# A change to a kernel

A Trainium2 kernel in raw Bass. Each change is traced through the code before it is run; then its result is given, and at the end why.

## The inputs

From the reference program:

~~~python
kernel_name = 'mk_decoder_postln_d1_seqx_r4_5ae26f'
~~~

The reference program's inputs, by name, type and shape:

~~~text
x: float32 [16, 112, 256]
ctx_768: float32 [16, 375, 192]
L0_attn_Wq: float32 [256, 256]
L0_attn_Wk: float32 [256, 64]
L0_attn_Wv: float32 [256, 64]
L0_attn_Wo: float32 [256, 256]
L0_xattn_Wq: float32 [256, 1024]
L0_xattn_Wk: float32 [192, 1024]
L0_xattn_Wv: float32 [192, 1024]
L0_xattn_Wout: float32 [1024, 256]
L0_xattn_bout: float32 [256]
L0_ffn_W1: float32 [1024, 256]
L0_ffn_b1: float32 [1024]
L0_ffn_W2: float32 [256, 1024]
L0_ffn_b2: float32 [256]
~~~

## The kernel

This version passes the check below. Parts that the changes do not touch are left out, as marked.

~~~python
from contextlib import ExitStack
import concourse.bass as bass
from concourse import mybir
F32 = mybir.dt.float32
F16 = mybir.dt.float16
ALU = mybir.AluOpType
ACT = mybir.ActivationFunctionType
AX = mybir.AxisListType
P = 128
NB, T, D = 16, 112, 256
NT = NB * T
NH_S, NG, DH_S = 16, 4, 16
NJ = NH_S // NG
DPAD = 32
SC, CD = 375, 192
NKEY = NB * SC
NH, DH = 8, 128
INNER = NH * DH
FF = 4 * D
LN_EPS = 1e-5
WSCALE = 32.0
NKT = -(-NKEY // P)
LAST_KEYS = NKEY - (NKT - 1) * P
NKP = NKT * P
GT = 4
NGRP = -(-NKT // GT)
QB = 256
NQB = NT // QB
QT = QB // P
KC = GT * P
QC = 448
# ... lines 32 to 38 stand in the diff
LIFT = 5.545177444479562 / SIM_SCALE
WA_Q, WA_K, WA_V = 0, NJ * P, NJ * P + P
WA_N = WA_V + NG * DH_S
CH = 1000
W12 = D * FF // P
WP = W12 // 4
NBLK = NH * NQB
NF_ALL = NBLK * NGRP
# ... lines 47 to 50 left out
MAIN_G = 9
MAIN_T = MAIN_G * GT
NW = 12
def build(nc, xT, x, WA, Wo, ctxT, Wq, Wk, Wv, Wout, bout, W1T, b1, W2T, b2, o_dram, out):
    with ExitStack() as top:
        base = -(-nc.sbuf_base // 32) * 32
        SBUF = nc.sbuf_usable_end // 32 * 32 - base
        top.enter_context(nc.sbuf_tensor("slab", [P, SBUF // 4], F32))
        def at(off, name, shape, dt):
            return nc.alloc_sbuf_tensor_at(name, shape, dt, offset=base + off)
# ... lines 61 to 88 stand in the diff
        b2_b, bout_b = [at(CTX + 8192 + 1024 * i, n, [P, D], F32) for i, n in enumerate(("b2_b", "bout_b"))]
        wall = at(WREG, "wall", [P, NH, NW, DH], F16)
        wpack = [wall[:, i, :, :] for i in range(2)]
        raw = [at(o, f"raw{r}", [P, NH, DH], F32)
               for r, o in enumerate((VREG, VREG + 4096, WREG, RING, RING + 4096))]
        NRAW = len(raw)
        wout_hi, wout_lo = [at(VREG + 8192 + i * 4096, n, [P, NH, D], F16) for i, n in enumerate(("wout_hi", "wout_lo"))]
        w_dram = nc.dram_tensor("w_scratch", (NH, P, NW * DH), F16, kind="Internal").ap()
        t_dram = nc.dram_tensor("t_scratch", (4, P, W12), F16, kind="Internal").ap()
        res = at(RING + 12 * 4096, "res", [T, NB, D], F32)
# ... lines 99 to 104 left out
        def chain(eng, s):
            n = [0]
            def run(ins):
                n[0] += 1
                ins.then_inc(s, 1)
# ... lines 110 to 114 left out
        wa_hi = at(KREG + 19968, "wa_hi", [P, 2, WA_N], F16)
        stage = [at(VREG + r * 8192, f"stage{r}", [P, 2, INNER], F32) for r in range(2)]
        prob = [at(o, f"prob{i}", [T, 2, NJ, T], F32)
                for i, o in enumerate((VREG + 16384, VREG + 19968, EREG + 12000))]
        qs = at(RING, "qs", [P, NJ, NTP], F16)
        kb_hi = at(RING + 4 * NTP * 2, "kb_hi", [P, NG, NTP], F16)
        kc_hi, kc_lo = [at(RING + (8 + i) * NTP * 2, n, [P, NTP], F16) for i, n in enumerate(("kc_hi", "kc_lo"))]
        vs = at(EREG, "vs", [T, (NB * NG * 2 + 1) * DH_S], F32)
# ... lines 123 to 133 stand in the diff
        w2_32 = at(VREG2 + 8192, "w2_32", [P, W12], F32)
# ... lines 135 to 142 stand in the diff
        s_tsave = sem("a_late_saved")
        SUMS = {6: 1, 7: 0}
        assert VREG + 23552 <= QREG and RING + 12 * NTP * 2 <= RING + 43392 and NTP * 24 <= 43392
        s_x, s_wa, s_wo, s_res = [sem(f"a_x{c}") for c in range(NQC)], sem("a_wa"), sem("a_wo"), sem("a_res")
        s_xh, s_xa, s_xs = sem("a_xh"), sem("a_xa"), sem("a_xs")
        s_stage = [sem(f"a_stage{r}") for r in range(2)]
        s_staged = sem("a_staged")
        s_const, s_g, s_prep, s_zero, s_split = sem("a_const"), sem("a_g"), sem("a_prep"), sem("a_zero"), sem("a_split")
# ... lines 151 to 155 left out
        (h_s, h_mx, h_st, h_exp, h_av, h_rd, h_nrm, h_wop, h_add, h_bn) = [
            sem("h_" + n) for n in ("s", "mx", "st", "exp", "av", "rd", "nrm", "wop", "add", "bn")]
# ... lines 158 to 162 left out
        START = {b: [("k", b - 2)] for b in range(2, NB - 2)}
# ... lines 164 to 169 left out
        def halves(n, src):
            return [(lambda st: st[:, 0, 0:n], src[0:P]), (lambda st: st[0:64, 1, 0:n], src[P:CD]),
                    (lambda st: st[64:P, 1, 0:n], src[P:CD])]
        tasks = [[(lambda st: st[:, :, 0:INNER], Wq.rearrange("(k p) n -> p k n", p=P))],
                 halves(INNER, Wk), halves(INNER, Wv)]
        tasks += [halves(CH, ctxT[:, c * CH:(c + 1) * CH]) for c in range(NKEY // CH)]
        def maxima_bank(u):
            return 6 if u < 2 else 0
        def values_bank(i):
            return (5, 7)[i]
        def batch_tokens(b, n=T):
            return slice(b * T, b * T + n)
# ... lines 182 to 188 stand in the diff
        e_hi = [at(EREG + i * 2048, f"e_hi{i}", [P, GT * QB], F16) for i in range(NEH)]
# ... lines 190 to 199 stand in the diff
         s_init) = [
            sem("b_" + n) for n in ("qk", "kept", "max", "sub", "hi", "exp", "cast", "lo", "av", "fold",
                                    "bc", "den", "oev", "olo", "od", "init")]
        s_side, s_half, s_free = sem("b_side"), sem("b_half"), sem("b_free")
        s_turned, s_row = sem("b_turned"), sem("b_row")
        def tiles_of(s):
            return NKT % GT if s == LAST_S else GT
        def cols_of(s):
            return tiles_of(s) * QB
# ... lines 209 to 216 left out
        def side_of(n, s):
            h, qb = n // NQB, n % NQB
            if n == -2:
                return ("v", s - 8, 0) if s >= 8 else None
            if s == 10 and (n < 0 or qb not in (4, 5)):
                return ("q", n + 3, (n + 3) // NQB) if n + 3 < NBLK else None
            if s == 6 and n >= 0 and qb in (5, 6):
                return ("q", n + 2, (n + 2) // NQB) if n + 2 < NBLK else None
# ... lines 225 to 234 left out
            return ("k", K_NEXT[qb - 4][s], h + 1) if s in K_NEXT[qb - 4] else None
        def behind(n, s):
            return 0 <= n < NBLK - NQB and (n % NQB, s) in ((4, 10), (5, 0), (5, 1), (5, 4), (5, 10), (6, 1), (6, 4))
        def ahead_of(n, s):
            return s == 6 and n >= 0 and n % NQB in (5, 6) and side_of(n, s) is not None
        ORDER = [(n, s) for n in range(-2, NBLK) for s in range(NGRP) if (n, s) >= (-2, NGRP - LEAD % NGRP)]
        SIDES = [(n, s, side_of(n, s)) for n, s in ORDER if side_of(n, s) is not None]
        DONE = {task: i + 1 for i, (n, s, task) in enumerate(SIDES)}
# ... lines 243 to 248 stand in the diff
            return v_tail[:, (g - MAIN_G) * GT:(g - MAIN_G) * GT + tiles_of(g), :]
        def steps():
            return [(f, f // NGRP, f % NGRP) for f in range(-LEAD, NF_ALL)]
        TAIL = NF_ALL - 15
        O_TURN = {3 * i: i for i in range(5)}
        BIASED = {6 + 2 * i: i for i in range(5)}
        O_PROJECT = {3 * i + 3 + x: (i, range(*w)) for i in range(4) for x, w in enumerate(((0, 3), (3, 6), (6, 8)))}
        NTL, NF = NT // P, FF // P
        FIRST = (0, 4, 8, 12, NTL)
        w1t = w12t[:, 0:W12].rearrange("p (k n) -> p k n", k=2)
        w2t = w12t[:, W12:2 * W12].rearrange("p (k n) -> p k n", k=NF)
        oT_hi = [at(KREG + 14336 + 2048 * r, f"oT_hi{r}", [P, NH, P], F16) for r in range(2)]
        oT_lo = [at(KREG + 18432 + 2048 * r, f"oT_lo{r}", [P, NH, P], F16) for r in range(2)]
        ident2 = at(WREG + 4096, "ident2", [P, P], F32)
        s_ident2 = sem("t_ident2")
        norm2 = [at(o, f"norm2_{r}", [P, D], F32) for r, o in enumerate((QREG, QREG + 1024, RUN, RUN + 1024))]
        h32 = [at(RING + 8192 + 2048 * r, f"h32_{r}", [P, 4 * P], F32) for r in range(3)]
        hT_hi = [at(RING + 14336 + 8192 * r, f"hT_hi{r}", [P, NF, 4 * P], F16) for r in range(2)]
        hT_lo = [at(RING + 30720 + 8192 * r, f"hT_lo{r}", [P, NF, 4 * P], F16) for r in range(2)]
# ... lines 268 to 294 left out
        with nc.Block() as block:
            @block.tensor
            def _(pe):
                def scores(f, past, more_sides, s, qpar):
                    if f >= 2 and (f - 2) % NGRP == 0:
                        pe.wait_ge(s_kept, past * NQB * NGRP + (f - 1))
                    elif f >= 2:
                        pe.wait_ge(s_max, past * NQB * (NGRP - 1) + maxima_before(f - 2))
                    n, head = f // NGRP, f // NGRP // NQB
                    made = [DONE["q", n, head]] if s == 0 and n >= 2 else []
                    made += [DONE["k", s, head]] if n % NQB == 0 and n > 0 else []
                    if made:
                        pe.wait_ge(s_free, more_sides + max(made))
                    for i in range(tiles_of(s)):
                        keys = slice((s * GT + i) * P, (s * GT + i + 1) * P)
                        for n, (k, q) in enumerate(((k_hi, q_hi), (k_hi, q_lo), (k_lo, q_hi))):
                            mm = pe.matmul(psum[:, 2 * (f % 2) + i // 2, (i % 2) * QB:(i % 2 + 1) * QB],
                                           lhsT=k[:, keys], rhs=q[:, qpar, :], start=(n == 0), stop=(n == 2))
                    mm.then_inc(s_qk, 1)
                def attend(f, more, more_sides):
# ... lines 315 to 317 left out
                    elif f % 2:
# ... lines 319 to 322 left out
                    n, h = f // NGRP, f // NGRP // NQB
                    if n % NQB == 0:
                        pe.wait_ge(s_free, more_sides + DONE["v", s, h])
                    v_f = v_of(h, s)
                    for i in range(tiles_of(s)):
                        tile = s * GT + i
                        last_tile = tile == NKT - 1
                        keys = slice(0, LAST_KEYS if last_tile else P)
                        for t in range(QT):
                            cols = slice(i * QB + t * P, i * QB + (t + 1) * P)
                            out_t = psum[:, 4 + n % 2, O_AT[t]:O_AT[t] + OW]
                            if t == 0:
                                pe.matmul(psum[:, 4 + n % 2, 0:VW], lhsT=e_hi_f[keys, cols], rhs=v_f[keys, i, 0:VW],
                                          start=(s == 0 and i == 0), stop=False)
                            else:
                                pe.matmul(out_t, lhsT=e_hi_f[keys, cols], rhs=v_f[keys, i, V_SUM],
                                          start=False, stop=False)
                                pe.matmul(out_t[:, 0:DH], lhsT=e_hi_f[keys, cols], rhs=v_f[keys, i, V_LO],
                                          start=False, stop=False)
                            mm = pe.matmul(out_t, lhsT=e_lo_f[keys, cols], rhs=v_f[keys, i, V_SUM],
                                           start=False, stop=last_tile and t == QT - 1)
                    mm.then_inc(s_av, 1)
                def chunk_products(c, j, pairs, first, last):
                    cols = slice(c * QC, (c + 1) * QC)
                    w = slice(WA_Q + j * P, WA_Q + (j + 1) * P)
                    for n, (k, (wt, xt)) in enumerate([(k, p) for p in pairs for k in range(2)]):
                        mm = pe.matmul(psum[:, j, 0:QC], lhsT=wt[:, k, w], rhs=xt[:, k, cols],
                                       start=first and n == 0, stop=last and n == 2 * len(pairs) - 1)
                    return mm
# ... lines 352 to 366 left out
                def project_chunk(c):
                    pe.wait_ge(s_xs, c + 1)
                    for j in rows_of(c):
                        pe.wait_ge(s_pl, (c - 1) * 5 + rows_of(c - 1).index(j) + 1)
                        chunk_products(c, j, [(wa_hi, yT_hi), (wa_hi, yT_lo), (wa_lo, yT_hi)], True,
                                       True).then_inc(s_pj, 1)
                def project_values(half):
                    if half == 1:
                        pe.wait_ge(h_mx, 2)
                    for i in range(8):
                        for n, (k, wt, xt) in enumerate([(k, wt, xt) for k in range(2) for wt, xt in (
                                (wa_hi, yT_hi), (wa_hi, yT_lo), (wa_lo, yT_hi))]):
                            mm = pe.matmul(psum[0:T, values_bank(half), i * 64:(i + 1) * 64],
                                           lhsT=xt[:, k, batch_tokens(8 * half + i)],
                                           rhs=wt[:, k, WA_V:WA_N], start=(n == 0), stop=(n == 5))
                    mm.then_inc(s_vj, 1)
                def self_scores(b, r):
# ... lines 384 to 386 left out
                    for jj in range(2):
                        mm = pe.matmul(psum[:, maxima_bank(u) + jj, 0:NG * T].rearrange("p (g t) -> p g t", g=NG),
                                       lhsT=qs[:, 2 * r + jj, batch_tokens(b, P)], rhs=kb_hi[:, :, batch_tokens(b)],
                                       start=True, stop=True)
                    mm.then_inc(h_s, 1)
                def scores_turned(b, r):
# ... lines 393 to 395 left out
                    for n, kc in enumerate((kc_hi, kc_lo)):
                        for gg in range(2):
                            g = 2 * r + gg
                            of = slice(g * DPAD, (g + 1) * DPAD)
                            pe.matmul(psum[:, 2 + gg, 0:NJ * T].rearrange("p (j t) -> p j t", j=NJ),
# ... lines 401 to 403 left out
                    for gg in range(2):
                        for j in range(NJ):
                            col = (j % 2) * NG + 2 * r + gg
                            mm = pe.matmul(psum[:, 2 + gg, j * T:(j + 1) * T],
                                           lhsT=mx[b % 2][:, j // 2, col:col + 1].broadcast_to([T, P]),
                                           rhs=neg16[:, :], start=False, stop=(j == NJ - 1))
                    mm.then_inc(h_st, 1)
                def weighted_v(b):
                    pe.wait_ge(h_exp, 2 * b + 2)
                    pe.wait_ge(*(h_nrm, b) if b else (s_v, 2))
                    for half in range(2):
                        for jp in range(2):
                            for g in range(NG):
                                i = ((b * NG + g) * 2 + 1 - jp) * DH_S
                                lhsT = vs[:, i:i + 2 * DH_S] if half == 0 else \
                                    ones48[:, (1 - jp) * DH_S:(3 - jp) * DH_S]
                                w = prob[(2 * b + g // 2) % 3][:, g % 2, :, :].rearrange(
                                    "p (jj jp) t -> p jp jj t", jp=2)[:, jp]
                                mm = pe.matmul(psum[g * DPAD:(g + 1) * DPAD, 4, half * 2 * T:(half + 1) * 2 * T]
                                               .rearrange("p (jj t) -> p jj t", jj=2), lhsT=lhsT, rhs=w,
                                               start=(jp == 0), stop=(jp == 1), tile_position=(0, g * DPAD))
                    mm.then_inc(h_av, 1)
                def project(b):
                    pe.wait_ge(h_nrm, b + 1)
                    if b:
                        pe.wait_ge(h_add, b)
                    for jj in range(2):
                        mm = pe.matmul(psum[0:T, 5, 0:D], lhsT=attT[:, jj, :], rhs=wo32[jj][:, :],
                                       start=(jj == 0), stop=(jj == 1))
                    mm.then_inc(h_wop, 1)
                def norm_transposes(b):
# ... lines 435 to 437 left out
                    for k in range(2):
                        mm = pe.transpose(psum[:, 6, k * T:(k + 1) * T], res[:, b, k * P:(k + 1) * P],
                                          ident[0:T, 0:T])
                    mm.then_inc(l_t, 1)
                def key_product(bank, h, c):
                    whi, wlo, wshi, wslo = [wpack[h % 2][:, 4 + j, :] for j in range(4)]
                    n = cols_of_keys(c)
                    for x, (w, y) in enumerate(((whi, ctx_hi), (whi, ctx_lo), (wlo, ctx_hi),
                                                (wshi, ctx_s), (wslo, ctx_s))):
                        mm = pe.matmul(psum[:, bank, 0:n], lhsT=w, rhs=y[:, c * KC:c * KC + n],
                                       start=(x == 0), stop=(x == 4))
                    return mm
                def value_product(bank, h, g):
                    whi, wlo, wshi, wslo = [wpack[h % 2][:, 8 + j, :] for j in range(4)]
                    for i in range(tiles_of(g)):
                        keys = slice((g * GT + i) * P, (g * GT + i + 1) * P)
                        for x, (y, w) in enumerate(((ctx_hi, whi), (ctx_hi, wlo), (ctx_lo, whi),
                                                    (ctx_s, wshi), (ctx_s, wslo))):
                            mm = pe.matmul(psum[:, bank, i * DH:(i + 1) * DH], lhsT=y[:, keys], rhs=w,
                                           start=(x == 0), stop=(x == 4))
                    return mm
                def query_product(bank, h, q0):
                    for x, (k, w, y) in enumerate([(k, w, y) for k in range(2) for w, y in (
                            (0, yT_hi), (0, yT_lo), (2, yT_hi))]):
                        mm = pe.matmul(psum[:, bank, 0:QB], lhsT=wpack[h % 2][:, w + k, :],
                                       rhs=y[:, k, q0:q0 + QB], start=(x == 0), stop=(x == 5))
                    return mm
                def cols_of_keys(c):
                    return tiles_of(c) * P
                def start_task(b, x):
                    what, index = START[b][x]
                    number = start_number(b, x)
                    if number:
                        pe.wait_ge(st_free, number)
                    if what == "k":
                        pe.wait_ge(s_staged, 3 + min(-(-(index + 1) * KC // CH), NKEY // CH))
                        key_product(7, 0, index).then_inc(st_full, 1)
                    else:
                        pe.wait_ge(l_lo, -(-(index + 1) * QB // T))
                        query_product(7, 0, index * QB).then_inc(st_full, 1)
                def self_attention():
# ... lines 479 to 489 left out
                    for b in range(NB):
# ... lines 491 to 498 left out
                        if b + 1 < NB:
# ... lines 500 to 502 left out
                        if b == 8:
                            pe.wait_ge(s_abs, 9)
                            pe.matmul(psum[:, 6, 0:8], lhsT=ones[:, :], rhs=sum_p[:, :],
                                      start=True, stop=True).then_inc(s_total, 1)
                        scores_turned(b, 1)
                        if b + 1 < NB:
# ... lines 509 to 513 left out
                        if b in START:
                            start_task(b, 0)
                        if b:
                            project(b - 1)
                        if norms:
                            norm_transposes(norms[1])
                        if b in START and len(START[b]) > 1:
                            start_task(b, 1)
# ... lines 522 to 536 stand in the diff
                    if n >= 0:
                        pe.wait_ge(s_sub, n_at * NGRP + NGRP)
                    for t in range(QT):
                        mm = pe.matmul(psum[:, 6, t * P:(t + 1) * P],
                                       lhsT=row_max[:, t:t + 1].broadcast_to([P, P]), rhs=ident16[:, :],
                                       start=True, stop=True)
                    mm.then_inc(s_bc, 1)
                def o_transposes(i):
# ... lines 545 to 550 left out
                    for h in range(NH):
                        mm = pe.transpose(psum[:, h // 4, (h % 4) * P:(h % 4 + 1) * P], raw[i % NRAW][:, h, :],
                                          ident2[:, :])
                    mm.then_inc(t_tr, 1)
                def o_project(i, heads=range(NH)):
                    p = i // 2
                    if heads[0] == 0:
                        pe.wait_ge(t_lo, i + 1)
                        if i == 0:
                            pe.wait_ge(s_free, len(SIDES))
                            pe.wait_ge(s_late, 48)
                        elif i == 6:
                            pe.wait_ge(s_sub, NF_ALL)
                        elif i % 2 == 0 and p >= 4:
                            pe.wait_ge(t_add, p)
                    for h in heads:
                        for n, (o, w) in enumerate(((oT_hi, wout_hi), (oT_hi, wout_lo), (oT_lo, wout_hi))):
                            mm = pe.matmul(psum[:, bank_of_projection(p), (i % 2) * D:(i % 2 + 1) * D],
                                           lhsT=o[i % 2][:, h, :], rhs=w[:, h, :],
                                           start=(h == 0 and n == 0), stop=(h == NH - 1 and n == 2))
                    if heads[-1] == NH - 1:
                        mm.then_inc(t_wp, 1)
                def n_transposes(p):
# ... lines 574 to 579 left out
                    for r in range(2):
                        for k in range(2):
                            mm = pe.transpose(psum[:, 5, k * 2 * P + r * P:k * 2 * P + (r + 1) * P],
                                              norm2[(2 * p + r) % 4][:, k * P:(k + 1) * P], ident2[:, :])
                    mm.then_inc(t_nt, 1)
                def up(c, turns):
                    pe.wait_ge(t_yl, pairs_before(c + 1))
                    n_cols = columns(c)
                    for f in turns:
# ... lines 589 to 591 left out
                        for n, (k, y) in enumerate([(k, y) for k in range(2) for y in (yT_hi, yT_lo)]):
                            mm = pe.matmul(psum[:, 2 + turn % 3, 0:n_cols], lhsT=w1t[:, k, f * P:(f + 1) * P],
                                           rhs=y[:, k, FIRST[c] * P:FIRST[c] * P + n_cols],
                                           start=(n == 0), stop=(n == 3))
                        mm.then_inc(t_f1, 1)
                def down(p, tiles_of_pair=(0, 1)):
# ... lines 598 to 600 left out
                    elif p == 5:
                        pe.wait_ge(t_add, 7)
                    elif p == 6:
                        pe.wait_ge(t_add2, 5)
                    elif tiles_of_pair[0] == 0:
                        pe.wait_ge(t_add2, p)
                    for r in tiles_of_pair:
                        cols = slice((2 * p + r - FIRST[c]) * P, (2 * p + r - FIRST[c] + 1) * P)
                        for n, (f, y) in enumerate([(f, y) for f in range(NF) for y in (hT_hi, hT_lo)]):
                            if r == 0 and y is hT_hi:
                                pe.wait_ge(t_hl, c * NF + f + 1)
                            mm = pe.matmul(output_of(2 * p + r), lhsT=y[c % 2][:, f, cols], rhs=w2t[:, f, :],
                                           start=(n == 0), stop=(n == 2 * NF - 1))
                        if r == 1 or p == 6:
                            mm.then_inc(t_f2, 1)
                def step(n, s, past=0):
                    n_at = n + past * NQB
                    number = side_number(n, s) + past * HEAD_SIDES
                    ahead = s + LEAD
                    target, ts = n + ahead // NGRP, ahead % NGRP
                    if ahead_of(n, s):
                        side(n, s, past, number)
# ... lines 623 to 625 left out
                    if task is not None and not behind(n, s) and not ahead_of(n, s):
                        side(n, s, past, number)
                    if n >= 0:
                        if s == 0 and n >= 2:
                            pe.wait_ge(s_olo, n_at - 1)
                        attend(n * NGRP + s, past * NQB * NGRP, past * HEAD_SIDES)
                    if task is not None and behind(n, s):
                        side(n, s, past, number)
# ... lines 634 to 646 left out
                for i, (f, n, s) in enumerate(steps()[0:LEAD]):
                    if i < 2:
                        pe.wait_ge((h_mx, h_exp)[i], 2 * NB)
                    if (n, s) == (-1, 10):
                        pe.wait_ge(l_lo, NB)
                    step(n, s)
                    if i == 0:
                        project(NB - 1)
# ... lines 655 to 657 left out
                blocks(0, 2 * NQB)
                with pe.Fori(0, NH // 2 - 2) as pairs:
                    blocks(2 * NQB, 4 * NQB, pairs * 2)
                blocks((NH - 2) * NQB, NBLK)
# ... lines 662 to 700 left out
            def _(a):
                def keep_scores(f):
# ... lines 703 to 706 left out
                    elif f == 12:
# ... lines 708 to 710 left out
                def exp_half(f):
# ... lines 712 to 714 left out
                        a.wait_ge(s_av, f - NEH + 1)
                    a.activation(e_hi[f % NEH][:, 0:n], ring[:, f % SLOTS, 0:n], ACT.Exp,
                                 scale=SIM_SCALE).then_inc(s_hi, 1)
                def exp_full(f):
                    slot = ring[:, f % SLOTS, 0:cols_of(f % NGRP)]
                    a.wait_ge(s_sub, f + 1)
                    if f % 2 == 0:
                        a.wait_ge(s_hi, f // 2 + 1)
# ... lines 723 to 740 stand in the diff
                    if n > 0:
                        a.wait_ge(s_od, n * 16)
                    for t in range(QT):
                        a.activation(o_buf[:, t, :], psum[:, 4 + n % 2, O_AT[t]:O_AT[t] + DH], ACT.Copy,
                                     scale=o_den[:, t:t + 1]).then_inc(s_oev, 1)
                def split_weights():
                    a.wait_ge(s_wa, 16)
                    for k in range(2):
                        a.activation(wa_hi[:, k, 0:WA_V].rearrange("p (m u d) -> p m u d", u=2, d=DH_S),
                                     wa32[:, k, 0:WA_V].rearrange("p (m e) -> p m e", e=DPAD)[:, :, 0:DH_S]
                                     .unsqueeze(2).broadcast_to([P, NJ * NG + NG, 2, DH_S]),
                                     ACT.Copy, scale=WSCALE).then_inc(s_split, 1)
                    a.activation(wa_hi[:, :, WA_V:WA_N], wa32[:, :, WA_V:WA_N], ACT.Copy,
                                 scale=WSCALE).then_inc(s_split, 1)
                def high_x(c):
                    cols = slice(c * QC, (c + 1) * QC)
                    a.wait_ge(s_x[c], 16)
                    a.activation(yT_hi[:, :, cols], x32[:, :, cols], ACT.Copy).then_inc(s_xa, 1)
                def evacuate_chunk(c):
                    cols = slice(c * QC, (c + 1) * QC)
                    a.wait_ge(s_pj, c * 5 + 1)
                    a.activation(kc_hi[:, cols], psum[:, NJ, 0:QC], ACT.Copy, scale=1 / WSCALE).then_inc(s_ph, 1)
                    a.wait_ge(s_ph, c * 5 + 1)
                    for g in range(NG):
                        of = slice(g * DPAD, (g + 1) * DPAD)
                        a.activation(kb_hi[of, g, cols], kc_hi[of, cols], ACT.Copy).then_inc(s_kd, 1)
                    for i, j in enumerate(rows_of(c)[1:]):
                        a.wait_ge(s_pj, c * 5 + i + 2)
                        a.activation(qs[:, j, cols], psum[:, j, 0:QC], ACT.Copy,
                                     scale=low_rows[:, 0:1]).then_inc(s_ph, 1)
                def exp_weights(b, r):
# ... lines 772 to 775 left out
                    a.activation(prob[u % 3][:, :, :, :].rearrange("p g j t -> p g (j t)"), psum[0:T, 2:4, 0:NJ * T],
                                 ACT.Exp, scale=DH_S ** -0.5).then_inc(h_exp, 1)
                def roots(i):
                    of = rstd[:, 4 * i:4 * i + 4]
                    a.wait_ge(s_agg, 6 * i + 5)
                    a.activation(of, of, ACT.Sqrt).then_inc(s_sq, 1)
                def norm_high(b):
                    a.wait_ge(l_t, b + 1)
                    a.activation(yT_hi[:, :, batch_tokens(b)],
                                 psum[:, 6, 0:2 * T].rearrange("p (k t) -> p k t", k=2),
                                 ACT.Copy).then_inc(l_hi, 1)
                def start_task(b, x):
                    what, index = START[b][x]
                    a.wait_ge(st_full, start_number(b, x) + 1)
                    if what == "q":
                        dst, src = q_hi[:, index, :], psum[:, 7, 0:QB]
                    else:
                        n = tiles_of(index) * P
                        dst, src = k_hi[:, index * KC:index * KC + n], psum[:, 7, 0:n]
                    a.activation(dst, src, ACT.Copy, scale=1 / WSCALE).then_inc(st_hi, 1)
                def self_attention():
# ... lines 797 to 803 left out
                    for b in range(NB):
# ... lines 805 to 835 left out
                def gelu(c, turns):
                    n_cols = columns(c)
                    for f in turns:
                        turn = c * NF + f
                        src = psum[:, 2 + turn % 3, 0:n_cols]
# ... lines 841 to 843 left out
                        ins = a.activation(h32[turn % 3][:, 0:n_cols], src, ACT.Gelu, bias=b1s[:, f:f + 1])
                        if f == 0 and c >= 2:
                            a.wait_ge(t_f2, pairs_before(c - 1))
                        if not cast_by_pool(c, f):
                            ins = a.activation(hT_hi[c % 2][:, f, 0:n_cols], src, ACT.Gelu, bias=b1s[:, f:f + 1])
                        ins.then_inc(t_ge, 1)
                self_attention()
                a.wait_ge(s_tsave, 32)
                number = 0
                for f, n, s in steps():
# ... lines 854 to 856 left out
                    if ahead_of(n, s):
                        high_half(n, s, number)
# ... lines 859 to 861 left out
                    if task is not None and not behind(n, s) and not ahead_of(n, s):
                        high_half(n, s, number)
                    if 0 <= weights < NF_ALL:
                        exp_full(weights)
                    if task is not None:
                        if behind(n, s):
                            high_half(n, s, number)
                        number += 1
# ... lines 870 to 878 left out
                def third_norms(c):
                    a.wait_ge(t_shift, c)
                    for i in tiles(c):
                        a.activation(res2[:, i, :], res2[:, i, :], ACT.Identity, bias=shift3[:, i:i + 1],
                                     scale=inv3[:, i:i + 1]).then_inc(t_n3a, 1)
# ... lines 884 to 918 left out
            def _(v):
                def low_part(dst_hi, dst_lo, src):
                    return v.scalar_tensor_tensor(dst_lo, src, 1 / WSCALE, dst_hi, ALU.mult, ALU.subtract)
# ... lines 922 to 933 left out
                def fold_max(n):
# ... lines 935 to 937 left out
                    v.tensor_tensor(fold[:, :], run_max[:, 0:2 * QB], run_max[:, 2 * QB:4 * QB],
                                    ALU.max).then_inc(s_fold, 1)
                def rows_max(n):
# ... lines 941 to 943 left out
                    v.tensor_reduce(row_max[:, :], fold_t[:, :, :, :].rearrange("p i t k -> p t i k"), AX.XY, ALU.max).then_inc(s_row, 1)
                def subtract(f):
                    n, s = f // NGRP, f % NGRP
                    t = tiles_of(s)
                    slot = ring[:, f % SLOTS, 0:t * QB].rearrange("p (i q) -> p i q", i=t)
                    v.wait_ge(s_bc, n + 1)
                    v.scalar_tensor_tensor(slot, slot, LIFT, psum[:, 6, 0:QB].unsqueeze(1).broadcast_to([P, t, QB]),
                                           ALU.add, ALU.subtract).then_inc(s_sub, 1)
                def invert_sums(n):
# ... lines 953 to 955 left out
                    v.reciprocal(o_den[:, :], psum[:, 4 + n % 2, O_AT[0] + DH:O_AT[1] + OW:O_AT[1] - O_AT[0]]).then_inc(s_den, 1)
                def add_low(n):
                    v.wait_ge(s_oev, n * QT + QT)
                    v.scalar_tensor_tensor(o_buf[:, 0, :], psum[:, 4 + n % 2, V_LO], o_den[:, 0:1], o_buf[:, 0, :],
                                           ALU.mult, ALU.add).then_inc(s_olo, 1)
                def low_weights(f):
                    n = cols_of(f % NGRP)
                    v.wait_ge(s_cast, f // 2 + 1)
                    v.wait_ge(s_av, f - NEL + 1)
                    v.tensor_tensor(e_lo[f % NEL][:, 0:n], ring[:, f % SLOTS, 0:n], e_hi[f % NEH][:, 0:n],
# ... lines 966 to 982 stand in the diff
                    v.wait_ge(s_x[c], 16)
                    if c == 0:
                        v.tensor_copy(yT_hi[:, :, cols], x32[:, :, cols]).then_inc(s_xh, 1)
                    v.wait_ge(*(s_xa, c) if c else (s_xh, 1))
                    v.tensor_tensor(yT_lo[:, :, cols], x32[:, :, cols], yT_hi[:, :, cols],
                                    ALU.subtract).then_inc(s_xs, 1)
                def split_weights():
                    v.wait_ge(s_split, 3)
                    for k in range(2):
                        for u in range(2):
                            lo, hi = [t[:, k, 0:WA_V].rearrange("p (m u d) -> p u m d", u=2, d=DH_S)[:, u]
                                      for t in (wa_lo, wa_hi)]
                            v.scalar_tensor_tensor(
                                lo, wa32[:, k, 0:WA_V].rearrange("p (m e) -> p m e", e=DPAD)[:, :, 0:DH_S],
# ... lines 997 to 999 left out
                def mask():
                    v.wait_ge(s_const, 1)
                    v.tensor_reduce(low_rows[:, :], ident[:, :].rearrange("p (g e) -> p g e", e=DPAD)[:, :, DH_S:DPAD],
                                    AX.XY, ALU.add).then_inc(s_mask, 1)
                    v.wait_ge(s_mask, 1)
                    v.tensor_scalar(low_rows[:, :], low_rows[:, :], 1 / WSCALE, None, ALU.mult).then_inc(s_mask, 1)
                def negative():
                    v.tensor_scalar(neg16[:, :], ident[0:T, 0:T], -1.0, None, ALU.mult).then_inc(s_mask, 1)
                def evacuate_chunk(c):
                    cols = slice(c * QC, (c + 1) * QC)
                    v.wait_ge(s_ph, c * 5 + 1)
                    v.scalar_tensor_tensor(kc_lo[:, cols], psum[:, NJ, 0:QC], 1 / WSCALE, kc_hi[:, cols],
                                           ALU.mult, ALU.subtract).then_inc(s_pl, 1)
                    for i, j in enumerate(rows_of(c)[1:]):
                        v.wait_ge(s_ph, c * 5 + i + 2)
                        v.scalar_tensor_tensor(qs[:, j, cols], psum[:, j, 0:QC], 1 / WSCALE,
                                               qs[:, j, cols], ALU.mult, ALU.subtract).then_inc(s_pl, 1)
                def evacuate_values(half):
                    v.wait_ge(s_vj, half + 1)
                    v.tensor_scalar(vs[:, 0:NB * NG * DPAD].rearrange("t (b g e) -> t b g e", b=NB, g=NG)
                                    [:, half * 8:half * 8 + 8, :, DH_S:DPAD],
                                    psum[0:T, values_bank(half), 0:512].rearrange("p (b g d) -> p b g d", b=8, g=NG),
                                    1 / WSCALE, None, ALU.mult).then_inc(s_v, 1)
                def maxima(b, r):
# ... lines 1024 to 1027 left out
                    v.tensor_reduce(mx[b % 2][:, r, :].rearrange("p (j g) -> p j g", j=2),
                                    psum[0:T, maxima_bank(u):maxima_bank(u) + 2, 0:NG * T].rearrange(
                                        "p j (g t) -> p j g t", g=NG),
                                    AX.X, ALU.max).then_inc(h_mx, 1)
                def normalise(b):
                    out_t = [psum[:, 4, half * 2 * T:(half + 1) * 2 * T].rearrange("p (jj t) -> p jj t", jj=2)
# ... lines 1034 to 1037 left out
                    v.reciprocal(rden[:, :, :], out_t[1]).then_inc(h_rd, 1)
# ... lines 1039 to 1041 left out
                    v.tensor_tensor(attT[:, :, :], out_t[0], rden[:, :, :], ALU.mult).then_inc(h_nrm, 1)
                def residual(b):
                    v.wait_ge(h_wop, b + 1)
                    v.tensor_tensor(res[:, b, :], psum[0:T, 5, 0:D], res[:, b, :], ALU.add).then_inc(h_add, 1)
                    v.wait_ge(h_add, b + 1)
                    v.bn_stats(stats[:, b, :], res[:, b, :]).then_inc(h_bn, 1)
                def statistics(i):
                    v.wait_ge(h_bn, 4 * i + 4)
                    for b in range(4 * i, 4 * i + 4):
                        v.bn_aggr(meanvar[:, b, :], stats[:, b, :]).then_inc(s_agg, 1)
                    v.wait_ge(s_agg, 6 * i + 4)
                    of = slice(4 * i, 4 * i + 4)
                    v.tensor_scalar(rstd[:, of], meanvar[:, of, 1], LN_EPS, None, ALU.add).then_inc(s_agg, 1)
                def inverse(i):
                    of = rstd[:, 4 * i:4 * i + 4]
# ... lines 1057 to 1059 left out
                def norm_low(b):
                    v.wait_ge(l_hi, b + 1)
                    v.tensor_tensor(yT_lo[:, :, batch_tokens(b)],
                                    psum[:, 6, 0:2 * T].rearrange("p (k t) -> p k t", k=2),
                                    yT_hi[:, :, batch_tokens(b)], ALU.subtract).then_inc(l_lo, 1)
                def start_task(b, x):
                    what, index = START[b][x]
                    v.wait_ge(st_hi, start_number(b, x) + 1)
                    if what == "q":
                        ins = low_part(q_hi[:, index, :], q_lo[:, index, :], psum[:, 7, 0:QB])
                    else:
                        n = tiles_of(index) * P
                        cols = slice(index * KC, index * KC + n)
                        ins = low_part(k_hi[:, cols], k_lo[:, cols], psum[:, 7, 0:n])
                    ins.then_inc(st_free, 1)
                def weight_sums(i):
                    v.wait_ge((s_w1, s_w2)[i], 16)
                    for x in range(4):
                        v.tensor_reduce(sum_p[:, 4 * i + x:4 * i + x + 1], (w1_32, w2_32)[i][:, x * WP:(x + 1) * WP],
                                        AX.X, ALU.add, apply_absolute_value=True).then_inc(s_abs, 1)
                def thresholds():
                    v.wait_ge(s_total, 1)
                    v.wait_ge(s_abs, 9)
                    v.tensor_reduce(sum_p[:, 0:2], psum[:, 6, 0:8].rearrange("p (w x) -> p w x", w=2),
                                    AX.X, ALU.add).then_inc(s_t, 1)
                    v.wait_ge(s_t, 1)
                    v.tensor_scalar(scale[:, :], sum_p[:, 0:2], 1.0 / (D * FF), 1e-8,
                                    ALU.mult, ALU.max).then_inc(s_t, 1)
                    v.wait_ge(s_t, 2)
                    v.tensor_scalar(above_of[:, :], scale[:, :], 0.5, None, ALU.mult).then_inc(s_t, 1)
                    v.tensor_scalar(below_of[:, :], scale[:, :], -0.5, None, ALU.mult).then_inc(s_t, 1)
                def self_attention():
# ... lines 1092 to 1108 left out
                    for b in range(NB):
                        norms = NORMS[b] if b in NORMS else ()
                        if b + 1 < NB:
# ... lines 1112 to 1118 left out
                        if b + 1 < NB:
# ... lines 1120 to 1136 left out
                    normalise(NB - 1)
# ... lines 1138 to 1221 left out
                v.memset(v_tail[:, :, V_ONE], 1.0).then_inc(s_init, 1)
# ... lines 1223 to 1315 left out
            def _(g):
# ... lines 1317 to 1348 left out
                g.memset(ones48[:, DH_S:2 * DH_S], 1.0).then_inc(s_prep, 1)
# ... lines 1350 to 1410 left out
                for f in range(NF_ALL):
                    n = cols_of(f % NGRP)
                    slot = ring[:, f % SLOTS, 0:n]
                    if f == TAIL - 1:
                        g.wait_ge(s_free, len(SIDES))
# ... lines 1416 to 1443 left out
            def _(sp):
                sp.dma_start(wa32[:, :, :], WA.rearrange("(k p) n -> p k n", p=P)).then_inc(s_wa, 16)
                for c in range(NQC):
                    cols = slice(c * QC, (c + 1) * QC)
                    sp.dma_start(x32[:, :, cols], xT[:, cols].rearrange("(k p) t -> p k t", p=P)).then_inc(s_x[c], 16)
                for i, task in enumerate(tasks):
                    if i >= 2:
                        sp.wait_ge(s_staged, i - 1)
                    for dst, src in task:
                        sp.dma_start(dst(stage[i % 2]), src).then_inc(s_stage[i % 2], 16)
                    if i == 1:
# ... lines 1455 to 1459 left out
                        sp.dma_start(res[:, :, :], x.rearrange("(b t) d -> t b d", t=T)).then_inc(s_res, 16)
                        sp.dma_start(b1s[:, :], b1).then_inc(s_bias, 16)
# ... lines 1462 to 1469 left out
                sp.dma_start(stage[1][:, :, :].rearrange("p k n -> p (k n)").rearrange("p (h n) -> p h n", h=NH),
                             Wout.rearrange("(h d) n -> d h n", d=DH)).then_inc(s_wout, 16)
# ... lines 1472 to 1477 left out
                sp.wait_ge(l_n, NB)
                sp.dma_start(res_dram.rearrange("(b t) d -> t b d", t=T), res[:, :, :]).then_inc(s_keep, 16)
                def store(h, qb):
                    sp.wait_ge(s_olo, h * NQB + qb + 1)
                    sp.dma_start(o_part[qb * QB:(qb + 1) * QB, h * DH:(h + 1) * DH].rearrange(
                        "(t p) w -> p t w", p=P), o_buf[:, :, :]).then_inc(s_od, 16)
                def turn(n):
# ... lines 1485 to 1487 left out
                    else:
                        sp.wait_ge(l_lo, NB)
                    sp.dma_start_transpose(fold_t[:, :, :, :].rearrange("p i t k -> p (i t) k"),
                                           fold[:, :]).then_inc(s_turned, 16)
                def load_tile(i):
                    sp.wait_ge(s_od, (NBLK - NQB + i // QT + 1) * 16)
# ... lines 1494 to 1499 left out
                for n in range(NBLK):
# ... lines 1501 to 1504 left out
                    if qb == 3 and h + 2 < NH:
                        sp.wait_ge(s_free, DONE["q", (h + 1) * NQB - 1, h])
# ... lines 1507 to 1509 left out
                    if (h, qb) == (NH - 1, 1):
                        sp.wait_ge(s_free, side_number(n, 0))
# ... lines 1512 to 1517 left out
                    if (h, qb) == (NH - 1, NQB - 3):
                        sp.wait_ge(s_free, side_number(NBLK - 2, 0))
# ... lines 1520 to 1571 left out
~~~

## The check

Each version is built for the chip and then run in the instruction-level simulator with its race detector on. The run must end, and the outputs must be finite and agree with the reference within bounds. A version can fail by a data race, a semaphore race, a deadlock, NaN or inf, wrong values, a read of memory that it has not written, or a refusal by the build. The simulator fills memory that was never written with NaN and refuses most reads of bytes that still belong to an earlier tile. The race detector takes semaphore waits and drains, with what follows from them, as order. Queue order serves between TensorE's matmuls and transposes, except in the row-tile case below; on another engine it does not order a compute instruction's write after an earlier compute instruction's read, whatever the distance. It also counts as data races, when nothing orders them, two engines on one PSUM bank and 32-partition quadrant, reads included; two matmuls from different row tiles of one tiling mode into one bank and quadrant; and two Pool instructions in which different Q7 cores both read or both write the same 16 partitions, the cores being counted from each operand's start partition. A wait on an engine's compute instruction covers its earlier compute instructions. Most reads of SBUF or PSUM bytes last written under another tensor's name are refused, padding included.

## Change 1, to the kernel above

~~~diff
--- before.py
+++ after.py
@@ -32,7 +32,7 @@
 NQC = NT // QC
 VW = 2 * DH + 1
 OW = DH + 1
-VS = 2 * DH + 4
+VS = 2 * DH + 8
 V_LO, V_HI, V_ONE, V_SUM = slice(0, DH), slice(DH, 2 * DH), slice(2 * DH, VW), slice(DH, VW)
 O_AT = (DH, 2 * DH + 16)
 SIM_SCALE = 1.5 * DH ** -0.5
@@ -61,28 +61,29 @@
         def sem(name):
             return top.enter_context(nc.semaphore(name))
         psum = top.enter_context(nc.psum_tensor("psum", [P, 8, 512], F32))
-        CTX = 15712
+        CTX = 15616
         WREG = CTX + 3 * NKP * 2
         VREG2 = WREG + 2 * NW * 256
-        VREG_SIZE, VTAIL_SIZE = MAIN_T * VS * 2, 5728
+        VREG_SIZE, VTAIL_SIZE = MAIN_T * VS * 2, (NKT - MAIN_T) * VS * 2
         KREG = VREG2 + VREG_SIZE
         VREG = KREG + 2 * NKP * 2
         VTAIL = VREG + VREG_SIZE
-        QREG = VTAIL + VTAIL_SIZE
+        QREG = VTAIL + VTAIL_SIZE + 48
         RING = QREG + 2048
         EREG = RING + SLOTS * 4096
         RUN = EREG + (NEH + NEL) * 2048
-        FOLD = RUN + 2048
-        SMALL = FOLD + 480
-        assert SMALL + 1056 <= SBUF and (NKT - MAIN_T) * VS * 2 <= VTAIL_SIZE
+        SMALL = RUN + 2048
+        assert SMALL + 1024 <= SBUF and QREG % 32 == 0
         yT_hi = at(0, "yT_hi", [P, 2, NT], F16)
         yT_lo = at(7168, "yT_lo", [P, 2, NT], F16)
         ident16 = at(14336, "ident16", [P, P], F16)
         ident = at(14592, "ident", [P, P], F32)
         stats = at(15104, "stats", [T, NB, 6], F32)
-        meanvar = at(15488, "meanvar", [T, NB, 2], F32)
-        rstd = at(15616, "rstd", [T, NB], F32)
-        b1s = at(15680, "b1s", [P, FF // P], F32)
+        meanvar = at(EREG + 16096, "meanvar", [T, NB, 2], F32)
+        rstd = at(EREG + 16224, "rstd", [T, NB], F32)
+        line = at(VTAIL, "line", [P, (VTAIL_SIZE + 48) // 2], F16)
+        line_at = VTAIL_SIZE // 2
+        b1s = line[:, line_at + 8:line_at + 24].bitcast(F32)
         ctx_hi, ctx_lo, ctx_s = [at(CTX + i * NKP * 2, n, [P, NKP], F16)
                                  for i, n in enumerate(("ctx_hi", "ctx_lo", "ctx_s"))]
         w12t = at(CTX, "w12t", [P, 2 * W12], F16)
@@ -123,11 +124,11 @@
         wa_lo = at(EREG + 8288, "wa_lo", [P, 2, WA_N], F16)
         attT = at(EREG + 11104, "attT", [P, 2, T], F32)
         wo32 = [at(o, f"wo{i}", [P, D], F32) for i, o in enumerate((RING + 11 * 4096 + 3072, RING + 43392))]
-        rden = at(FOLD, "rden", [P, 2, T], F32)
-        mx = [at(FOLD + 896 + 32 * r, f"mx{r}", [T, 2, 8], F16) for r in range(2)]
-        low_rows = at(FOLD + 960, "low_rows", [P, 1], F32)
-        neg16 = at(FOLD + 992, "neg16", [T, T], F16)
-        ones48 = at(FOLD + 1216, "ones48", [T, 3 * DH_S], F32)
+        rden = at(RUN, "rden", [P, 2, T], F32)
+        mx = [at(SMALL + 32 * r, f"mx{r}", [T, 2, 8], F16) for r in range(2)]
+        low_rows = at(SMALL + 64, "low_rows", [P, 1], F32)
+        neg16 = at(SMALL + 96, "neg16", [T, T], F16)
+        ones48 = at(SMALL + 320, "ones48", [T, 3 * DH_S], F32)
         w1_32 = stage[0][:, :, :].rearrange("p k n -> p (k n)")
         wout32 = stage[1][:, :, :].rearrange("p k n -> p (k n)")
         wsplit = at(VREG2, "wsplit", [P, 2, W12], F16)
@@ -135,8 +136,8 @@
         t12 = at(VREG + 8192, "t12", [P, 2, W12], F16)
         below = at(VREG, "below", [P, W12], F16)
         ones = at(EREG + 15584, "ones", [P, P], F32)
-        sum_p = at(FOLD + 1408, "sum_p", [P, 8], F32)
-        scale, above_of, below_of = [at(FOLD + 1440 + 32 * i, n, [P, 2], F32)
+        sum_p = at(SMALL + 512, "sum_p", [P, 8], F32)
+        scale, above_of, below_of = [at(SMALL + 544 + 32 * i, n, [P, 2], F32)
                                      for i, n in enumerate(("scale", "above_of", "below_of"))]
         s_w1, s_w2, s_wout = sem("a_w1"), sem("a_w2"), sem("a_wout")
         s_abs, s_total, s_t, s_tern, s_wl = sem("a_abs"), sem("a_total"), sem("a_t"), sem("a_ternary"), sem("a_wout_lo")
@@ -182,7 +183,7 @@
         k_hi = at(KREG, "k_hi", [P, NKP], F16)
         k_lo = at(KREG + NKP * 2, "k_lo", [P, NKP], F16)
         v_main = [at(o, f"v_main{i}", [P, MAIN_T, VS], F16) for i, o in enumerate((VREG, VREG2))]
-        v_tail = at(VTAIL, "v_tail", [P, NKT - MAIN_T, VS], F16)
+        v_tail = line[:, 0:line_at].rearrange("p (t w) -> p t w", w=VS)
         q_hi = at(QREG, "qx_hi", [P, 2, QB], F16)
         q_lo = at(QREG + 1024, "qx_lo", [P, 2, QB], F16)
         ring = at(RING, "ring", [P, SLOTS, GT * QB], F32)
@@ -190,10 +191,10 @@
         e_lo = [at(EREG + (NEH + i) * 2048, f"e_lo{i}", [P, GT * QB], F16) for i in range(NEL)]
         run_max = at(RUN, "run_max", [P, GT * QB], F16)
         fold = run_max[:, 0:2 * QB]
-        row_max = at(SMALL, "row_max", [P, QT], F16)
+        row_max = line[:, line_at:line_at + QT]
         fold_t = at(14592, "fold_t", [P, 2, QT, P], F16)
-        o_den = at(15616, "o_den", [P, QT], F32)
-        o_buf = at(SMALL + 32, "o_buf", [P, QT, DH], F32)
+        o_den = line[:, line_at + 4:line_at + 8].bitcast(F32)
+        o_buf = at(SMALL, "o_buf", [P, QT, DH], F32)
         LATE, LOW_AHEAD = NF_ALL - 14, 2
         s_lo_odd = sem("b_lo_odd")
         (s_qk, s_kept, s_max, s_sub, s_hi, s_exp, s_cast, s_lo, s_av, s_fold, s_bc, s_den, s_oev, s_olo, s_od,
@@ -243,6 +244,8 @@
         def side_number(n, s):
             return sum((m, t) < (n, s) for m, t, task in SIDES)
         HEAD_SIDES = side_number(2 * NQB, 0) - side_number(NQB, 0)
+        def side_bank(n, s):
+            return 5 if n < 0 and side_number(n, s) % 2 else 7
         def v_of(h, g):
             if g < MAIN_G:
                 return v_main[h % 2][:, g * GT:(g + 1) * GT, :]
@@ -522,15 +525,21 @@
                     weighted_v(NB - 1)
                 def side(n, s, past, number):
                     what, index, h = side_of(n, s)
-                    pe.wait_ge(s_free, number)
+                    bank = side_bank(n, s)
+                    if n >= 0:
+                        pe.wait_ge(s_free, number)
+                    elif number > 1:
+                        pe.wait_ge(s_free, number - 1)
+                    elif number == 1:
+                        pe.wait_ge(h_add, NB)
                     if what == "k":
-                        mm = key_product(7, h, index)
+                        mm = key_product(bank, h, index)
                     elif what == "v":
                         if index == 0 and h >= 2:
                             pe.wait_ge(s_pack, past * 16 + (h - 1) * 16)
-                        mm = value_product(7, h, index)
+                        mm = value_product(bank, h, index)
                     else:
-                        mm = query_product(7, h, index % NQB * QB)
+                        mm = query_product(bank, h, index % NQB * QB)
                     mm.then_inc(s_side, 1)
                 def spread(n, n_at):
                     pe.wait_ge(s_row, n_at + 2)
@@ -723,18 +732,19 @@
                     a.activation(slot, slot, ACT.Exp, scale=SIM_SCALE).then_inc(s_exp, 1)
                 def high_half(n, s, number):
                     what, index, h = side_of(n, s)
+                    bank = side_bank(n, s)
                     a.wait_ge(s_side, number + 1)
                     if what == "q":
-                        dst, src = q_hi[:, index % 2, :], psum[:, 7, 0:QB]
+                        dst, src = q_hi[:, index % 2, :], psum[:, bank, 0:QB]
                     elif what == "k":
                         cols = slice(index * KC, index * KC + tiles_of(index) * P)
-                        dst, src = k_hi[:, cols], psum[:, 7, 0:tiles_of(index) * P]
+                        dst, src = k_hi[:, cols], psum[:, bank, 0:tiles_of(index) * P]
                     else:
                         t = tiles_of(index)
                         if index == 0 and h == 1:
                             a.wait_ge(s_init, 3)
                         dst = v_of(h, index)[:, :, V_HI]
-                        src = psum[:, 7, 0:t * DH].rearrange("p (g d) -> p g d", g=t)
+                        src = psum[:, bank, 0:t * DH].rearrange("p (g d) -> p g d", g=t)
                     a.activation(dst, src, ACT.Copy, scale=1 / WSCALE).then_inc(s_half, 1)
                 def store_output(n):
                     a.wait_ge(s_den, n + 1)
@@ -966,17 +976,18 @@
                                     ALU.subtract).then_inc(s_lo_odd, 1)
                 def low_half(n, s, halves):
                     what, index, h = side_of(n, s)
+                    bank = side_bank(n, s)
                     v.wait_ge(s_half, halves)
                     if what == "q":
-                        ins = low_part(q_hi[:, index % 2, :], q_lo[:, index % 2, :], psum[:, 7, 0:QB])
+                        ins = low_part(q_hi[:, index % 2, :], q_lo[:, index % 2, :], psum[:, bank, 0:QB])
                     elif what == "k":
                         cols = slice(index * KC, index * KC + tiles_of(index) * P)
-                        ins = low_part(k_hi[:, cols], k_lo[:, cols], psum[:, 7, 0:tiles_of(index) * P])
+                        ins = low_part(k_hi[:, cols], k_lo[:, cols], psum[:, bank, 0:tiles_of(index) * P])
                     else:
                         t = tiles_of(index)
                         group = v_of(h, index)
                         ins = low_part(group[:, :, V_HI], group[:, :, V_LO],
-                                       psum[:, 7, 0:t * DH].rearrange("p (g d) -> p g d", g=t))
+                                       psum[:, bank, 0:t * DH].rearrange("p (g d) -> p g d", g=t))
                     ins.then_inc(s_free, 1)
                 def split_x(c):
                     cols = slice(c * QC, (c + 1) * QC)
~~~

### Trace

1. The hunks in order.
 - VS goes 260→264, the row width of v_main and v_tail.
 - The map: CTX 15712→15616, VTAIL_SIZE computed, QREG gains 48 bytes, FOLD is removed. meanvar and rstd go to EREG+16096 and +16224. A new tensor "line" covers v_tail, and b1s becomes a bitcast view of it.
 - rden goes to RUN. mx, low_rows, neg16 and ones48 go to SMALL.
 - sum_p, scale, above_of and below_of go to SMALL+512 and up.
 - v_tail becomes a view of line.
 - row_max and o_den become views of line; o_buf goes to SMALL.
 - side_bank is new: bank 5 for odd side numbers with n<0, else 7.
 - PE side(), ACT high_half and DVE low_half use that bank. The PE waits change to s_free number-1, or h_add NB.

2. Space and alignment. NKT=47, MAIN_T=36, NKP=6016.
 - VREG_SIZE=36·264·2=19008 and VTAIL_SIZE=11·264·2=5808.
 - WREG=15616+36096=51712, VREG2=57856, KREG=76864, VREG=100928, VTAIL=119936.
 - QREG=119936+5856=125792=32·3931, so the assert on QREG holds. RING=127840.
 - SLOTS, NEH and NEL are not printed. The other regions grow by 576+88+40 (two VREGs, tail); CTX loses 96; FOLD loses 480 and the end 32. The net is +96 bytes against a passing layout.
 - If SLOTS is 16 and NEH+NEL is 8, the end is 212832, under 212992 (224 KiB less 16 KiB) by 160. A small base fits; the exact base is not printed.

3. Are the views of line legal? It has 5856/2=2928 columns and line_at=2904. row_max takes 2904..2906, o_den 2908..2912 (8 bytes, two F32), b1s 2912..2928 (32 bytes, eight F32=FF/P). Byte offsets 5816 and 5824 and the row pitch 5856 are multiples of 4, as element-size alignment requires. v_tail is 2904=11·264 columns, so the rearrange is exact.

4. Can early tensors destroy b1s, loaded once by SP and read by gelu at the end? b1s lies at VREG+24832..24864. stage ends at VREG+16384 and prob1 at VREG+23552; wout_lo ends at VREG+16384. v_tail writes stop at VTAIL+5808, and row_max and o_den are apart. Every writer uses the name line, so the name rule is kept. Tail tensors in the omitted lines 268–294 cannot be checked.

5. meanvar and rstd at EREG+16096..16288. ones is [P,P] F32 at EREG+15584, ending exactly at 16096; prob2 ends at 15584. The later users are the e_hi/e_lo slots. Their first writes follow s_sub, which follows s_bc, then the transposed fold; the first turn has "sp.wait_ge(l_lo, NB)". l_lo at 16 follows all normalising, hence every use of rstd. fold_t now ends at 15616=CTX, so it no longer covers meanvar.

6. The SMALL area. mx 0..64, low_rows 64..96, neg16 96..320, ones48 320..512, sum_p 512..544, then three blocks of 32 to 640. No overlap. o_buf covers 0..1024, first written by store_output(0), well after l_lo NB. Self-attention's reads of these tensors precede that through PE and s_qk.

7. rden at RUN shares bytes with run_max. Does the first run_max write come after normalise(15) reads rden? PE issues scores(0) at i=0 before project(15), so a writer at f=0 would be unordered. In keep_scores, only three lines follow "elif f == 12:", which leaves room for its wait and one activation into the ring. The s_max count per block is NGRP-1, so s=0 has no maximum operation. The first maximum is thus that of f=1. PE reaches scores(1) only after project(15), which has "pe.wait_ge(h_nrm, b + 1)", that is 16, incremented by the multiply that reads rden. s_qk 2 therefore carries the order. The body of the maximum is not printed, so a little doubt remains.

8. The banks of the sides before n=0, run by hand.
 - Number 0: bank 7, no s_free wait; the old wait was for 0, so nothing is lost.
 - Number 1: bank 5, waits h_add 16. Bank 5 last held project(15); residual(15) reads it and increments h_add to 16. This closes the bank conflict.
 - Number 2: bank 7, s_free≥1, so low_half of side 0 has read bank 7. Number 3: bank 5, s_free≥2, side 1 read. The pattern continues.
 - ACT waits s_side number+1 and DVE waits s_half, so readers of one bank stay ordered. PE on the other bank meets neither.

9. Does waiting h_add 16 on PE hang? Each step has at most one side, so side 1 is no earlier than i=1, and project(15) is issued after step i=0. residual(15) needs only h_wop 16. A hang would need DVE to place low_half(1) before residual(15); lines 1223–1315 are not printed, but the norms must finish before (-1,10), which favours an early residual.

10. Bank 5 and attend. Block 0 accumulates in bank 4, block 1 in bank 5. Between them, (0,10) has side ("q",3), which waits s_free≥number, so all earlier sides, bank 5 included, have been read. For n≥0 the bank is 7 with the full wait, also inside Fori, where n stays nonnegative.

11. Destinations. Side q2 at (-1,10) overwrites q_hi[:,0]; its s_side comes after earlier PE scores in the queue, as matmuls complete in order. The v groups use stride 2112: group 7 spans VREG+14784..16896, touching stage1 and prob0; group 9 spans 19008..21120, touching prob0 and prob1. Those probs are last read by weighted_v(15), issued before the sides. ACT also has "a.wait_ge(s_tsave, 32)" ahead of its steps. Attend waits s_free for each v group, so relaxing PE's wait exposes no unread product.

12. Weighed: no fault is found in the printed lines. The riskiest new access is side 1 in bank 5 against residual(15), closed by "pe.wait_ge(h_add, NB)"; next is rden under run_max, closed by the h_nrm wait of project(15). What remains is the narrow margin and unseen DVE order. The forecast is that the version passes.

Verdict before the run: it passes the check (chance of passing: 75 in 100).

### Result

The version passed the check. It also gave the right result on a Trainium2 chip.

## Why change 1 passed

A near version was refused by the build:

~~~text
AssertionError: SBUF tensor row_max_122 offset=142256 not aligned to 32
  line 1579, in kernel: build(nc, **args, o_dram=o_dram, out=out)
  line 193, in build: row_max = at(LINE, "row_max", [P, QT], F16)
  line 60, in at: return nc.alloc_sbuf_tensor_at(name, shape, dt, offset=base + off)
~~~

From that version to this one:

~~~diff
--- before.py
+++ after.py
@@ -69,6 +69,5 @@
         VREG = KREG + 2 * NKP * 2
         VTAIL = VREG + VREG_SIZE
-        LINE = VTAIL + VTAIL_SIZE
-        QREG = LINE + 48
+        QREG = VTAIL + VTAIL_SIZE + 48
         RING = QREG + 2048
         EREG = RING + SLOTS * 4096
@@ -83,5 +82,7 @@
         meanvar = at(EREG + 16096, "meanvar", [T, NB, 2], F32)
         rstd = at(EREG + 16224, "rstd", [T, NB], F32)
-        b1s = at(LINE + 16, "b1s", [P, FF // P], F32)
+        line = at(VTAIL, "line", [P, (VTAIL_SIZE + 48) // 2], F16)
+        line_at = VTAIL_SIZE // 2
+        b1s = line[:, line_at + 8:line_at + 24].bitcast(F32)
         ctx_hi, ctx_lo, ctx_s = [at(CTX + i * NKP * 2, n, [P, NKP], F16)
                                  for i, n in enumerate(("ctx_hi", "ctx_lo", "ctx_s"))]
@@ -183,5 +184,5 @@
         k_lo = at(KREG + NKP * 2, "k_lo", [P, NKP], F16)
         v_main = [at(o, f"v_main{i}", [P, MAIN_T, VS], F16) for i, o in enumerate((VREG, VREG2))]
-        v_tail = at(VTAIL, "v_tail", [P, NKT - MAIN_T, VS], F16)
+        v_tail = line[:, 0:line_at].rearrange("p (t w) -> p t w", w=VS)
         q_hi = at(QREG, "qx_hi", [P, 2, QB], F16)
         q_lo = at(QREG + 1024, "qx_lo", [P, 2, QB], F16)
@@ -191,7 +192,7 @@
         run_max = at(RUN, "run_max", [P, GT * QB], F16)
         fold = run_max[:, 0:2 * QB]
-        row_max = at(LINE, "row_max", [P, QT], F16)
+        row_max = line[:, line_at:line_at + QT]
         fold_t = at(14592, "fold_t", [P, 2, QT, P], F16)
-        o_den = at(LINE + 8, "o_den", [P, QT], F32)
+        o_den = line[:, line_at + 4:line_at + 8].bitcast(F32)
         o_buf = at(SMALL, "o_buf", [P, QT, DH], F32)
         LATE, LOW_AHEAD = NF_ALL - 14, 2
~~~

The riskiest placement is `row_max`, `o_den` and `b1s` in the 48 bytes behind v_tail. `VS = 2 * DH + 8` gives 264, so VTAIL_SIZE is 11·264·2 = 5808 bytes, which is 181.5·32. VTAIL is 119936 = 32·3748, so the gap starts at 125744, 16 bytes past a multiple of 32.

The rule comes from the message: a tensor that this kernel's `at` places at a fixed offset must start at a multiple of 32. In the near version `row_max = at(LINE, "row_max", [P, QT], F16)` sits at 125744, and 142256 − 125744 gives base 16512. `b1s` at LINE + 16 = 125760 = 32·3930 was aligned and was allocated earlier without complaint. `o_den` at LINE + 8 is misaligned too, but the build stopped before it (not run).

Here only `line = at(VTAIL, "line", ...)` is allocated, at an aligned offset, and row_max, o_den, b1s and v_tail are views of it. The allocator does not test views. Their starts, 5808, 5816 and 5824 bytes into the row, meet the Trainium skill's rule that an operand starts at a multiple of its element size. The `+ 48` brings QREG to 125792 = 32·3931, which the assert checks.

The bank 5 sides are kept right by `pe.wait_ge(h_add, NB)` and `pe.wait_ge(s_free, number - 1)`; no run shows either removed.

The trace in hindsight. Step 3 came nearest to deciding the case: it tested the views' offsets as multiples of 4 and their column counts. Step 2 checked QREG against 32. Neither said that a separate allocation at 125744 would break the 32-byte rule, or that VTAIL itself must satisfy it, so the reason for the single tensor was missed.

Step 2 guessed SLOTS and NEH+NEL. With its sizes and the base 16512 from the message, the end is 229344, 32 bytes under 224 KiB; the usable end is not printed. Steps 5, 7 and 9 rested on left-out lines for the first e_hi and run_max writes and DVE's order. The pass settles the fit, and for the simulated run the races and the hang.

To carry over. When small tensors are moved into a gap whose start depends on a row width, compute each fixed allocation's offset modulo 32; views into one aligned tensor need only element alignment for their operands, unless a DMA transpose uses them.
